# A change to a kernel

A Trainium2 kernel in raw Bass. Each change is traced through the code before it is run; then its result is given, and at the end why.

## The inputs

The reference program's inputs, by name, type and shape:

~~~text
x: float32 [2, 1024, 256]
ctx_1024: float32 [2, 154, 256]
g_xattn: float32 [4]
g_ffn: float32 [4]
L0_xattn_Wq: float32 [256, 256]
L0_xattn_Wk: float32 [256, 256]
L0_xattn_Wv: float32 [256, 256]
L0_xattn_gru_wih: float32 [768, 256]
L0_xattn_gru_whh: float32 [768, 256]
L0_xattn_gru_bih: float32 [768]
L0_xattn_gru_bhh: float32 [768]
L0_xattn_slot_norm_w: float32 [256]
L0_xattn_input_norm_w: float32 [256]
L0_ffn_packed_weight: int32 [16384]
L0_ffn_weight_scale: float32 [1]
L0_ffn_bias: float32 [256]
L1_xattn_wq: float32 [256, 256]
L1_xattn_bq: float32 [256]
L1_xattn_wk: float32 [256, 256]
L1_xattn_bk: float32 [256]
L1_xattn_wv: float32 [256, 256]
L1_xattn_bv: float32 [256]
L1_xattn_wo: float32 [256, 256]
L1_xattn_bo: float32 [256]
L1_ffn_weight: float32 [256, 256]
L1_ffn_aux_weight1: float32 [256, 256]
L1_ffn_aux_weight2: float32 [256, 256]
L1_ffn_bias: float32 [256]
L2_xattn_Wq: float32 [256, 256]
L2_xattn_bq: float32 [256]
L2_xattn_Wk: float32 [256, 256]
L2_xattn_bk: float32 [256]
L2_xattn_Wv: float32 [256, 256]
L2_xattn_bv: float32 [256]
L2_xattn_Wo: float32 [256, 256]
L2_xattn_bo: float32 [256]
L2_ffn_Wr: float32 [8, 256]
L2_ffn_br: float32 [8]
L2_ffn_W1: float32 [8, 1024, 256]
L2_ffn_b1: float32 [8, 1024]
L2_ffn_W2: float32 [8, 256, 1024]
L2_ffn_b2: float32 [8, 256]
L3_xattn_Wq: float32 [256, 256]
L3_xattn_bq: float32 [256]
L3_xattn_Wk: float32 [256, 256]
L3_xattn_bk: float32 [256]
L3_xattn_Wv: float32 [256, 256]
L3_xattn_bv: float32 [256]
L3_ffn_router_w: float32 [32, 256]
L3_ffn_router_bias: float32 [32]
L3_ffn_gate_w: float32 [32, 128, 256]
L3_ffn_up_w: float32 [32, 128, 256]
L3_ffn_down_w: float32 [32, 256, 128]
L3_ffn_sgate_w: float32 [512, 256]
L3_ffn_sup_w: float32 [512, 256]
L3_ffn_sdown_w: float32 [256, 512]
~~~

## The kernel

This version passes the check below. Parts that the changes do not touch are left out, as marked.

~~~python
import itertools
from contextlib import ExitStack
import concourse.bass as bass
from concourse import mybir
F32 = mybir.dt.float32
BF16 = mybir.dt.bfloat16
I32 = mybir.dt.int32
U32 = mybir.dt.uint32
ALU = mybir.AluOpType
ACT = mybir.ActivationFunctionType
AX = mybir.AxisListType
P = 128
B, S, D, M = 2, 1024, 256, 154
C = D // P
T = B * S // P
GT = 4
GN = GT * P
# ... lines 18 to 25 left out
E4, K4, F4 = 32, 4, 128
NT4 = K4 * T + E4
NQ = NT4 // 4
REGION = T
SPARE = E4 * REGION
EX = 12
DX = D + EX
# ... lines 33 to 39 stand in the diff
NEWTON = 3
class Chain:
    def __init__(self, eng, sem, per_turn=0, turn=0):
        self.eng, self.sem, self.n = eng, sem, 0
        self.base, self.per_turn = turn * per_turn, per_turn
    def step(self, ins):
        ins.then_inc(self.sem, 1)
        self.n += 1
# ... lines 48 to 53 left out
        self.sem, self.base, n = sem, {}, 0
# ... lines 55 to 57 left out
    def at(self, stage, n):
        return self.sem, self.base[stage] + n
class Alternate:
    def __init__(self, even, odd):
        self.series = even, odd
    def of(self, stage):
        return self.series[stage % 2].sem
    def at(self, stage, n):
        return self.series[stage % 2].at(stage, n)
def weight(ap):
    return ap.rearrange("(c p) n -> p c n", p=P)
def build(nc, d, out, last_stage):
    ctx = ExitStack()
    with ctx:
        def sb(name, shape, dt=F32):
            return ctx.enter_context(nc.sbuf_tensor(name, shape, dt))
        def sem(name):
            return ctx.enter_context(nc.semaphore(name))
        def series(name, totals):
            return Series(sem(name), totals)
        psum = ctx.enter_context(nc.psum_tensor("psum", [P, 8, 512], F32))
        bank = [psum[:, i] for i in range(8)]
        x_tok = sb("x_tok", [P, T, D])
        ident = sb("ident", [P, P])
# ... lines 82 to 84 left out
        arena = sb("arena", [P, 32768])
        used = [0]
# ... lines 87 to 92 left out
        xn = sb("xn", [P, G, GT, DX])
# ... lines 94 to 144 left out
        used[0] = 0
# ... lines 146 to 172 left out
        scale_ln = sb("scale_ln", [P, G, GT])
        pidx = sb("pidx", [P, 2], I32)
        pcol = sb("pcol", [P, 1])
        side = sb("side", [P, 4608])
# ... lines 177 to 184 stand in the diff
        yout = side[:, 3592:4104].rearrange("p (u n) -> p u n", u=2)
# ... lines 186 to 195 stand in the diff
        kpT6 = carve(C * BM).rearrange("p (c n) -> p c n", c=C)
        kq6 = carve(C * BM).rearrange("p (c n) -> p c n", c=C)
        bias6 = carve(BM)
        bq6 = carve(C * P).rearrange("p (c n) -> p c n", c=C)
        vals6 = carve(B * D).rearrange("p (b n) -> p b n", b=B)
        vals6R = carve(B * D).rearrange("p (b n) -> p b n", b=B)
        sc6 = carve(2 * GT * M).rearrange("p (u t m) -> p u t m", u=2, t=GT)
# ... lines 203 to 212 stand in the diff
        wr7 = side[:, 4224:4224 + C * E4].rearrange("p (c n) -> p c n", c=C)
        br7 = side[:, 4288:4288 + E4]
# ... lines 215 to 230 stand in the diff
        iota_e = sb("iota_e", [P, 32])
        iota_n = sb("iota_n", [P, 96])
        zeros = sb("zeros", [P, DX])
        route = {}
        for s_, E_, K_, NT_, region in ((5, E2, 1, NT2, xq[:].rearrange("p u n -> p (u n)").bitcast(F32)),
                                      (7, E4, K4, NT4, arena[:, TAIL:TAIL + 2172])):
            at = [0]
            def part(cols, dt=F32):
                r = region[:, at[0]:at[0] + cols]
                at[0] += cols
                return r if dt is F32 else r.bitcast(dt)
            TT = T if s_ == 5 else GT
            route[s_] = dict(
                E=E_, K=K_, NT=NT_,
# ... lines 245 to 247 left out
                index_f=part(TT * K_).rearrange("p (t k) -> p t k", k=K_),
                hot=part(TT * K_ * E_ // 2, BF16).rearrange("p (t k e) -> p t k e", t=TT, k=K_),
                any_hot=part(TT * E_ // 2, BF16).rearrange("p (t e) -> p t e", t=TT),
                earlier=part((T + 1) * E_ // 2, BF16).rearrange("p (t e) -> p t e", t=T + 1),
                place=part(TT * E_).rearrange("p (t e) -> p t e", t=TT),
                picked=(part(T * E_).rearrange("p (t e) -> p t e", t=T) if s_ == 5 else
                        part(GT * 2 * E4).rearrange("p (t k e) -> p t k e", t=GT, k=2)),
                slot=part(T * K_).rearrange("p (t k) -> p t k", k=K_),
                slot_i=part(T * K_, I32).rearrange("p (t k) -> p t k", k=K_),
# ... lines 257 to 263 stand in the diff
                route[5] |= dict(start=part(2 * E_))
            else:
                route[7] |= dict(share=part(GT * K_).rearrange("p (t k) -> p t k", k=K_), total=part(GT),
                                 gap_b=part(P // 2, BF16), rowid=part(NT_), unused_row=part(NT_), first_row=part(NT_, I32))
            assert at[0] <= region.shape[1], at[0]
        SLOTS = 2 * G
        ZEROINGS = 1 + (SPARE + 1 + 63) // 64
        r7 = route[7]
# ... lines 272 to 295 left out
        def slot(n):
            count = iter(range(16))
# ... lines 298 to 303 left out
            def ahead(*op):
# ... lines 305 to 387 left out
        cvec_ready = series("cvec_ready", {l: 1 for l in range(2)})
# ... lines 389 to 393 left out
        rows_summed = sem("rows_summed")
        ln_ready = {s: sem(f"ln_ready{s}") for s in (3, 4, 6, 7)}
        route_consts = sem("route_consts")
# ... lines 397 to 402 stand in the diff
        count_done, tiles_ready, start_done, passed_ready, expert_done, expert_ready = (
# ... lines 404 to 418 stand in the diff
         qgate_ready, qhid_ready, qhidT_ready, w7_loaded) = (
            sem(k) for k in ("shares_shifted", "shares_exp", "shared_hid", "shared_done", "shared_added", "shared_down",
# ... lines 421 to 427 stand in the diff
        scored6, scores_read6, max_ready6, exp_ready6, turned6, main_copied6, rest_copied6, pv_done6 = (
            sem(k) for k in ("scored6", "scores_read6", "max_ready6", "exp_ready6", "turned6", "main_copied6",
                             "rest_copied6", "pv_done6"))
# ... lines 431 to 433 left out
        xn_ready = Alternate(series("xn_ready_even", {s: G for s in (0, 2, 4, 6)}), series("xn_ready_odd", {s: G for s in (1, 3, 5, 7)}))
        turned = series("turned", {0: G * C, 1: G * C, 5: G * C, 6: 2 * G * C})
        xnT_ready = series("xnT_ready", {0: G * C, 1: G * C, 5: G * C, 6: 2 * G * C})
# ... lines 437 to 456 left out
        gate_done = {k: sem(f"gate_{k}_done") for k in ("hn", "r", "z", "xn")}
        gate_read = {k: sem(f"gate_{k}_read") for k in ("hn", "r", "z", "xn")}
# ... lines 459 to 466 left out
        def route_constants_gpsimd(pool):
            pool.memset(zeros[:], 0.0).then_inc(route_consts, 1)
            pool.memset(ones_bf[:], 1.0).then_inc(route_consts, 1)
# ... lines 470 to 529 left out
        def hot_vector(dve, ch, g):
# ... lines 531 to 533 left out
                dve.memset(r["earlier"][:, 0], 0.0).then_inc(earlier_ready.sem, 1)
            dve.wait_ge(*logits_done.at(7, g + 1))
            dve.tensor_tensor(r["logits"], logit_bank.rearrange("p (t e) -> p t e", t=GT),
                              br7.unsqueeze(1).broadcast_to([P, GT, E4]), ALU.add).then_inc(logits_read.sem, 1)
# ... lines 538 to 563 left out
                dve.tensor_tensor(r["earlier"][:, n + 1], r["earlier"][:, n], r["any_hot"][:, t],
                                  ALU.add).then_inc(earlier_ready.sem, 1)
# ... lines 566 to 590 left out
        def tiles_vector(dve, ch):
# ... lines 592 to 596 left out
            ch.step(dve.tensor_copy(r["count"][0:E4, 0:1], r["count_i"][0:E4, 1:2]))
            ch.settle()
            ch.step(dve.tensor_scalar(r["count"][0:E4, 2:3], r["count"][0:E4, 0:1], -1.0, float(REGION), ALU.mult, ALU.add))
            ch.settle()
            ch.step(dve.tensor_scalar(r["gap_b"][0:E4], ones[0:E4], r["count"][0:E4, 2:3], None, ALU.mult))
            dve.tensor_scalar(r["tiles_b"][0:E4], ones[0:E4], r["count"][0:E4, 0:1], None, ALU.mult).then_inc(tiles_ready.sem, 1)
# ... lines 603 to 605 left out
            ch.step(dve.tensor_copy(r["count"][0:E4, 1:2], bank[4][0:E4, 128:129]))
            ch.settle()
            dve.tensor_scalar(r["passed"][0:E4], iota_n[0:E4, 0:NT4], r["count"][0:E4, 1:2], None,
                              ALU.is_ge).then_inc(passed_ready.sem, 1)
        def rows_vector(dve, ch):
# ... lines 611 to 621 left out
            ch.step(dve.tensor_copy(r["expert"][0:1, 0:NQ], quad[:, :, 0]))
            ch.settle()
            dve.tensor_scalar(rowid, rowid, pcol[:], None, ALU.add).then_inc(expert_ready.sem, 1)
        def route_tensor(pe, s, wr, wr_loaded, free):
            r = route[s]
            E = r["E"]
# ... lines 628 to 640 left out
            pe.wait_ge(*earlier_ready.at(s, T))
            pe.wait_ge(*hot_ready.at(s, G))
            for n in range(T):
                dst = bank[4][:, n * E:(n + 1) * E]
                ins = pe.matmul(dst, before[:], r["any_hot"][:, n], start=True, stop=(n == 0))
                if n:
                    ins = pe.matmul(dst, ones_bf[:], r["earlier"][:, n], start=False, stop=True)
            ins.then_inc(ranks_done.sem, 1)
            pe.matmul(bank[5][0:E, 0:1], r["earlier"][:, T], ones_bf[:, 0:1], start=True, stop=True).then_inc(count_done.sem, 1)
            pe.wait_ge(*tiles_ready.at(s, 1))
            pe.matmul(bank[6][:, 0:E], r["tiles_b"][0:E], upto[0:E, 0, 0:E], start=True, stop=True)
# ... lines 652 to 658 stand in the diff
                if g >= 2:
                    act.wait_ge(*logits_done.at(s, g - 1))
                copy_turned(act, s, g, place(s, g))
        def route_vector(dve, ch, s, br):
            r = route[s]
            E, K, NT = r["E"], r["K"], r["NT"]
            dve.wait_ge(route_consts, 7)
            for g in range(G):
                ts_ = slice(g * GT, (g + 1) * GT)
                dve.wait_ge(*logits_done.at(s, g + 1))
                dve.tensor_tensor(r["logits"][:, ts_], bank[2 + g % 2][:, 0:GT * E].rearrange("p (t e) -> p t e", t=GT),
                                  br.unsqueeze(1).broadcast_to([P, GT, E]), ALU.add).then_inc(logits_read.sem, 1)
# ... lines 671 to 692 left out
                        ins = dve.tensor_tensor(r["earlier"][:, n + 1], r["earlier"][:, n], r["any_hot"][:, n], ALU.add)
                    else:
                        ins = dve.tensor_copy(r["earlier"][:, 1], r["any_hot"][:, 0])
                    ins.then_inc(earlier_ready.sem, 1)
            dve.wait_ge(*count_done.at(s, 1))
            ch.step(dve.tensor_scalar(r["count_i"][0:E, 0:1], bank[5][0:E, 0:1], P - 1.0, None, ALU.add))
            ch.settle()
            ch.step(dve.tensor_scalar(r["count_i"][0:E, 1:2], r["count_i"][0:E, 0:1], 7, None, ALU.arith_shift_right))
            ch.settle()
            ch.step(dve.tensor_copy(r["count"][0:E, 0:1], r["count_i"][0:E, 1:2]))
            ch.settle()
            dve.tensor_scalar(r["tiles_b"][0:E], ones[0:E], r["count"][0:E, 0:1], None, ALU.mult).then_inc(tiles_ready.sem, 1)
            dve.wait_ge(*start_done.at(s, 1))
# ... lines 706 to 712 stand in the diff
                                             bank[4][:, 0:T * E].rearrange("p (t e) -> p t e", t=T), ALU.mult, ALU.add))
            ch.settle()
            for k in range(K):
                ch.step(dve.tensor_tensor(r["picked"], r["hot"][:, :, k], r["place"], ALU.mult))
# ... lines 717 to 726 left out
            dve.tensor_copy(r["expert"][0:1], r["expert_f"][0:1]).then_inc(expert_ready.sem, 1)
        def scatter_gpsimd(pool):
# ... lines 729 to 731 left out
            for n in range(T):
                pool.indirect_dma_start(xs5, bass.IndirectOffsetOnAxis(route[5]["slot_i"][:, n, 0:1].bitcast(U32), 0),
                                        xn[:, n // GT, n % GT, 0:D5], None).then_inc(scattered.sem, 16)
        def scatter7_gpsimd(pool, g):
            pool.wait_ge(*slots_ready.at(7, g + 1))
            for t in range(GT):
                n = g * GT + t
                for k in range(K4):
                    pool.indirect_dma_start(xs7, bass.IndirectOffsetOnAxis(r7["slot_i"][:, n, k:k + 1].bitcast(U32), 0),
                                            xn[:, g, t], None).then_inc(scattered.sem, 16)
                if t < GT - 1:
                    pool.wait_ge(*scattered.at(7, 16 * K4 * (n + 1)))
# ... lines 744 to 775 left out
        def share_scalar(act, g):
            act.wait_ge(shares_shifted, g + 1)
            act.activation(route[7]["share"], route[7]["share"], ACT.Exp).then_inc(shares_exp, 1)
# ... lines 779 to 781 left out
        def shared_gate_vector(dve, ch, k):
# ... lines 783 to 789 left out
            dve.scalar_tensor_tensor(hshared[:, h], tanh_s[:, k % 2], 0.5, up, ALU.mult, ALU.mult).then_inc(shared_hid, 1)
        def shared_add_vector(dve, g):
            for half in range(2):
                dve.wait_ge(shared_down, 2 * g + half + 1)
                t0 = g * GT + 2 * half
                xs = x_tok[:, t0:t0 + 2].rearrange("p t d -> p (t d)")
                dve.scalar_tensor_tensor(xs, bank[6 + half], gain(7), xs, ALU.mult, ALU.add).then_inc(shared_added, 1)
# ... lines 797 to 802 left out
        def quads_sync(sp):
            def load(q, u):
                for t in range(4):
                    row = sp.value_load(first_row[0:1, bass.ds(4 * q + t, 1)], min_val=0, max_val=SPARE * P)
                    sp.dma_start(qin[:, u, t], xs7[bass.ds(row, P), :]).then_inc(in_loaded[u].sem, 16)
            sp.wait_ge(*expert_ready.at(7, 1))
            sp.wait_ge(*scattered.at(7, T * K4 * 16))
# ... lines 810 to 812 left out
            sp.dma_start(DW[:, 24:32], d["down"][24 * F4:32 * F4].rearrange("(e p) n -> p e n", p=P)).then_inc(w7_loaded, 16)
            def step(q, u):
                sp.wait_ge(*in_turned.at(7, 2 * (q + 1)))
                sp.wait_ge(selected7, q + 1)
                load(q + 2, u)
# ... lines 818 to 820 left out
            for u in range(2):
                sp.wait_ge(*sent[u].at(7, NQ // 2 * 64))
# ... lines 823 to 826 left out
        def quads_tensor(pe):
# ... lines 828 to 831 left out
            def turn_in(u, turn):
                pe.wait_ge(*in_loaded[u].at(7, 64 * turn + 64))
                for c in range(C):
                    for t in range(4):
                        ins = pe.transpose(bank[c][:, t * P:(t + 1) * P], qin[:, u, t, c * P:(c + 1) * P], ident[:])
                    ins.then_inc(in_turned.sem, 1)
            def hidden(q, u, experts):
                pe.wait_ge(*inT_ready.at(7, 2 * q + 2))
                for t, e in enumerate(experts):
# ... lines 841 to 847 stand in the diff
                pe.wait_ge(qhid_ready, q + 1)
                for t in range(4):
                    ins = pe.transpose(bank[4][:, t * P:(t + 1) * P], qhid[:, u, t], ident[:])
                ins.then_inc(hidden_turned.sem, 1)
            def output(q, u, experts, first=False):
                if not first:
                    pe.wait_ge(*out_ready.at(7, q))
                pe.wait_ge(qhidT_ready, q + 1)
                for t, e in enumerate(experts):
                    ins = pe.matmul(bank[6 + t // 2][:, (t % 2) * D:(t % 2 + 1) * D], qhidT[:, u, t * P:(t + 1) * P],
                                    arena[:, bass.ds(e * D + DOWN0, D)], start=True, stop=True)
                ins.then_inc(out_done.sem, 1)
            def step(q, now):
                u = q % 2
                ahead = experts_of(q + 1)
                hidden(q + 1, 1 - u, ahead)
                turn_in(u, q // 2 + 1)
                output(q, u, now, q == 0)
                turn_hidden(q + 1, 1 - u)
                return ahead
# ... lines 868 to 870 left out
            now = experts_of(0)
# ... lines 872 to 875 left out
            for q in range(NQ - 2):
                now = step(q, now)
            ahead = experts_of(NQ - 1)
# ... lines 879 to 882 left out
        def quads_scalar(act):
            def copy_in(q, u):
                for c in range(C):
                    act.wait_ge(*in_turned.at(7, 2 * q + c + 1))
                    act.activation(qinT[:, u, c], bank[c], ACT.Copy).then_inc(inT_ready.sem, 1)
            def tanh_gate(q, u):
                act.wait_ge(*hidden_done.at(7, q + 1))
                gate = psum[:, 2:4].rearrange("p b (t w n) -> p (b t) w n", t=2, w=2)[:, :, 0]
                act.activation(qtanh[:, u], gate, ACT.Tanh, scale=0.5).then_inc(qtanh_ready, 1)
            def copy_hidden(q, u):
                act.wait_ge(*hidden_turned.at(7, q + 1))
                act.activation(qhidT[:, u], bank[4], ACT.Copy).then_inc(qhidT_ready, 1)
# ... lines 895 to 905 left out
        def quads_vector(dve):
            up = psum[:, 2:4].rearrange("p b (t w n) -> p (b t) w n", t=2, w=2)[:, :, 1]
            gate = psum[:, 2:4].rearrange("p b (t w n) -> p (b t) w n", t=2, w=2)[:, :, 0]
            def hidden(q, u):
                dve.wait_ge(qtanh_ready, q + 1)
                dve.scalar_tensor_tensor(qtanh[:, u], qtanh[:, u], 1.0, gate, ALU.add, ALU.mult).then_inc(qgate_ready, 1)
                dve.wait_ge(qgate_ready, q + 1)
                dve.scalar_tensor_tensor(qhid[:, u], qtanh[:, u], 0.5, up, ALU.mult, ALU.mult).then_inc(qhid_ready, 1)
            def select(q, u, turn):
                dve.wait_ge(*in_loaded[u].at(7, 64 * turn + 64))
                extras = qin[:, u, :, D:]
                four = slice(4 * q, 4 * q + 4) if isinstance(q, int) else bass.ds(q * 4, 4)
                dve.tensor_tensor(mine[:, u], extras[:, :, 0:K4], rowid[:, four].unsqueeze(2).broadcast_to([P, 4, K4]), ALU.is_equal).then_inc(chosen_ready, 1)
                dve.wait_ge(*chosen.at(7, 4 * q + 1))
                dve.tensor_tensor(picked7[:, u], extras[:, :, K4:].rearrange("p t (w k) -> p t w k", w=2),
                                  mine[:, u].unsqueeze(2).broadcast_to([P, 4, 2, K4]), ALU.mult).then_inc(chosen_ready, 1)
                dve.wait_ge(*chosen.at(7, 4 * q + 2))
                dve.tensor_reduce(weight_row[:, u], picked7[:, u], AX.X, ALU.add).then_inc(chosen_ready, 1)
                dve.wait_ge(*chosen.at(7, 4 * q + 3))
                dve.scalar_tensor_tensor(no_token[:, u], weight_row[:, u, :, 1], 0.0, unused_row[:, four], ALU.is_equal,
                                         ALU.mult).then_inc(chosen_ready, 1)
                dve.wait_ge(*chosen.at(7, 4 * q + 4))
                dve.sem_inc(selected7, 1)
            def copy_out(q, u):
                dve.wait_ge(selected7, q + 1)
                dve.tensor_tensor(row_i[:, u], no_token[:, u], weight_row[:, u, :, 1], ALU.add)
                dve.wait_ge(*out_done.at(7, q + 1))
                for t in range(4):
                    ins = dve.tensor_scalar(qout[:, u, t * D:(t + 1) * D], bank[6 + t // 2][:, (t % 2) * D:(t % 2 + 1) * D],
                                            weight_row[:, u, t, 0:1], None, ALU.mult)
                ins.then_inc(out_ready.sem, 1)
# ... lines 937 to 946 left out
            for j in range(1, NQ // 2 - 1):
                hidden(2 * j + 1, 1)
                dve.wait_ge(*sent[0].at(7, 64 * j))
# ... lines 950 to 952 left out
                dve.wait_ge(*sent[1].at(7, 64 * j))
# ... lines 954 to 956 left out
            for u in range(2):
                dve.wait_ge(*sent[u].at(7, 64 * (NQ // 2 - 1)))
                copy_out(NQ - 2 + u, u)
        def scatter_out_gpsimd(pool):
            for q in range(NQ):
                u = q % 2
                pool.wait_ge(*out_ready.at(7, q + 1))
                for t in range(4):
                    pool.indirect_dma_start(ys7, bass.IndirectOffsetOnAxis(row_i[:, u, t:t + 1].bitcast(U32), 0),
                                            qout[:, u, t * D:(t + 1) * D], None).then_inc(sent[u].sem, 16)
        def combine7_vector(dve, ch):
            dve.wait_ge(shared_added, 2 * G)
            ch.settle()
            for g in range(G):
                dve.wait_ge(*gathered_in[g].at(7, 16))
                xs = x_tok[:, g * GT:(g + 1) * GT]
                for k in range(K4):
                    ins = dve.tensor_tensor(xs, xs, gathered7[:, g * GT:(g + 1) * GT, k], ALU.add)
                    if k < K4 - 1:
# ... lines 976 to 984 stand in the diff
            def step(q, u):
# ... lines 986 to 997 stand in the diff
        def expert_tiles_tensor(pe):
            ex = route[5]["expert"]
            def turn_in(u, turn):
                pe.wait_ge(*in_loaded[u].at(5, 16 * turn + 16))
# ... lines 1002 to 1053 stand in the diff
            def copy_in(i, u):
                act.wait_ge(*in_turned.at(5, i + 1))
                act.activation(xinT[:, u], bank[0][:, 0:C * P], ACT.Copy).then_inc(inT_ready.sem, 1)
            def rectify(i, u):
# ... lines 1058 to 1081 stand in the diff
                    dve.wait_ge(*out_ready.at(5, i - 1))
                dve.wait_ge(*in_loaded[u].at(5, 16 * turn + 16))
                dve.scalar_tensor_tensor(token_row5[:, u:u + 1], xin[:, u, D:D + 1], rowid5[:, one], xin[:, u, D + 1:D + 2],
                                         ALU.is_equal, ALU.mult).then_inc(chosen.sem, 1)
                dve.wait_ge(*chosen.at(5, i + 1))
                dve.scalar_tensor_tensor(no_token5[:, u:u + 1], token_row5[:, u:u + 1], 0.0, unused_row5[:, one],
                                         ALU.is_equal, ALU.mult).then_inc(selected5, 1)
            def copy_out(i, u):
                dve.wait_ge(selected5, i + 1)
                dve.tensor_tensor(row_i5[:, u:u + 1], token_row5[:, u:u + 1], no_token5[:, u:u + 1], ALU.add)
                e = dve.value_load(ex[0:1, bass.ds(i, 1)], min_val=0, max_val=E2 - 1)
                dve.wait_ge(*out_done.at(5, i + 1))
                dve.tensor_tensor(yout[:, u], bank[6 + u][:, 0:D], b2row[:, bass.ds(e * D, D)], ALU.add).then_inc(out_ready.sem, 1)
            dve.wait_ge(w5_loaded, 4 * 16)
# ... lines 1096 to 1125 stand in the diff
                pool.wait_ge(*out_ready.at(5, i + 1))
                pool.indirect_dma_start(ys5, bass.IndirectOffsetOnAxis(row_i5[:, u:u + 1].bitcast(U32), 0), yout[:, u],
                                        None).then_inc(sent[u].sem, 16)
        def combine_parts(dve, ch, g):
# ... lines 1130 to 1136 left out
        def single_context_tensor(pe):
            pe.wait_ge(max_found, 3)
            pe.wait_ge(*inT_ready.at(5, NT2))
            pe.wait_ge(*out_ready.at(5, NT2))
            pe.transpose(bank[0][0:3, 0:P], max6[:, 0:3], ident[:]).then_inc(max_turned, 1)
# ... lines 1142 to 1175 left out
        def single_context_vector(dve, ch):
# ... lines 1177 to 1185 left out
            dve.tensor_scalar(max6[0:3, 4:7], ident[0:3, 0:3], max6[0:3, 3:4], None, ALU.mult).then_inc(max_diag, 1)
# ... lines 1187 to 1306 left out
        def single_vector(dve, ch):
            def scores(g):
# ... lines 1309 to 1311 left out
                for half in range(2):
                    dve.wait_ge(scored6, 2 * g + half + 1)
# ... lines 1314 to 1507 left out
        def shift_parts_gpsimd(pool, n):
            u = n % 2
            part = lambda k: neg_bf.rearrange("p t (j q) -> p t j q", j=4)[:, :, :, 4 * k:4 * k + 4]
# ... lines 1511 to 1515 left out
            pool.tensor_copy(part(0), neg[:, u]).then_inc(neg_split, 1)
            pool.wait_ge(neg_split, 5 * n + 1)
            pool.tensor_tensor(neg_left[:, 0], neg[:, u], part(0), ALU.subtract).then_inc(neg_split, 1)
            pool.wait_ge(neg_split, 5 * n + 2)
            pool.tensor_copy(part(1), neg_left[:, 0]).then_inc(neg_split, 1)
            pool.wait_ge(neg_split, 5 * n + 3)
            pool.tensor_tensor(neg_left[:, 1], neg_left[:, 0], part(1), ALU.subtract).then_inc(neg_split, 1)
            pool.wait_ge(neg_split, 5 * n + 4)
            pool.tensor_copy(part(2), neg_left[:, 1]).then_inc(neg_split, 1)
# ... lines 1525 to 1531 left out
        def context_slots_tensor(pe):
# ... lines 1533 to 1553 left out
            half = 3 * D // 2
# ... lines 1555 to 1573 left out
        def slot_iterations_tensor(pe):
# ... lines 1575 to 1589 left out
            def turn(it):
# ... lines 1591 to 1595 left out
                for q in range(G):
# ... lines 1597 to 1600 left out
                    elif q == 2:
# ... lines 1602 to 1604 left out
                        pe.wait_ge(gate_read["xn"], it * 8 + 8)
# ... lines 1606 to 1635 left out
                def input_part(q, o):
# ... lines 1637 to 1641 left out
                    if j >= 1:
                        pe.wait_ge(gate_read["xn"], it * 8 + 8 + j)
# ... lines 1644 to 1648 left out
                    for gate, k in enumerate(("r", "z", "xn")):
                        cols = slice(gate * D + o * P, gate * D + (o + 1) * P)
                        gate_block(k, cols, [vWs[:, b]], [e_main[:, b, n0:n0 + GN]], False, True).then_inc(gate_done[k], 1)
# ... lines 1652 to 1760 left out
        def mha_tensor(pe):
            def fill(op):
                r = ring[op]
                if r >= 2:
                    by = emptied_by[r - 2]
                    pe.wait_ge(ring_emptied[by], emptied_by[:r - 1].count(by))
# ... lines 1767 to 1902 left out
        def context_slots_scalar(act):
# ... lines 1904 to 1918 left out
            half = 3 * D // 2
# ... lines 1920 to 1928 left out
        def slot_iterations_scalar(act):
            act.wait_ge(c_rms, 4)
            def turn(it):
# ... lines 1932 to 1949 left out
                def candidate(q, o):
                    j = 2 * q + o
                    act.wait_ge(gate_read["xn"], it * 8 + 8 + j + 1)
# ... lines 1953 to 1969 left out
        def ternary_scalar(act):
            for g in range(G):
                if g >= 2:
                    act.wait_ge(*project_ready.at(1, g - 1))
                for c in range(C):
                    act.wait_ge(*turned.at(1, g * C + c + 1))
                    act.activation(qT[:, g % 2, c, 0:GN], bank[c].bitcast(BF16)[:, 0:GN], ACT.Copy).then_inc(xnT_ready.sem, 1)
# ... lines 1977 to 2035 left out
        def mha_scalar(act):
# ... lines 2037 to 2046 left out
            def shift(n):
                src = filled(("shift", n))
                act.activation(negT[:, n % 2], src.bitcast(BF16)[:, 0:GN], ACT.Copy).then_inc(ring_emptied["scalar"], 1)
# ... lines 2050 to 2097 left out
        def slot_iterations_vector(dve):
            steps = sem("slot_steps")
            def turn(it):
# ... lines 2101 to 2155 left out
                def argument(q, o):
# ... lines 2157 to 2160 left out
                    dve.wait_ge(gate_done["xn"], it * 8 + j + 1)
                    dve.tensor_tensor(cand[:, o], bank[7][:], gate_u[:, o], ALU.add).then_inc(gate_read["xn"], 1)
                def new_slots(q, o):
# ... lines 2164 to 2167 left out
                    dve.wait_ge(gate_done["xn"], it * 8 + 2 * q + 2)
# ... lines 2169 to 2367 left out
        def _(sp):
# ... lines 2369 to 2373 left out
            for k, name in enumerate(("wq0", "wk0", "wv0")):
                sp.dma_start(wqkv0[:, k], weight(d[name])).then_inc(w0_loaded, 16)
            sp.dma_start(wih, weight(d["wih"])).then_inc(w0_loaded, 16)
            sp.dma_start(whh, weight(d["whh"])).then_inc(w0_loaded, 16)
            sp.dma_start(vec0[:, 0:8], d["vec0"].rearrange("p (v c) -> p v c", c=C)).then_inc(w0_loaded, 16)
            sp.dma_start(packed[:], weight(d["packed"])).then_inc(w1_loaded, 16)
# ... lines 2380 to 2382 left out
            for k, name in enumerate(("tri_wT", "tri_a1T", "tri_a2")):
                sp.dma_start(wtri[:, k], weight(d[name])).then_inc(w3_loaded, 16)
            if last_stage >= 5:
                sp.wait_ge(route_consts, 1)
                sp.dma_start(xs5.rearrange("(t p) d -> p t d", p=P),
                             zeros[:, 0:D5].unsqueeze(1).broadcast_to([P, NT2, D5])).then_inc(zeroed, 16)
# ... lines 2389 to 2392 left out
            if last_stage >= 2:
                sp.wait_ge(*x_done.at(0, G))
                for l in range(2):
                    for k, name in enumerate(("wq", "wk", "wv", "wo")):
                        sp.dma_start(wmha[:, l, k], weight(d[f"{name}{l + 1}"])).then_inc(wmha_loaded[l], 16)
                    sp.dma_start(vmha[:, l], d[f"vec{l + 1}"].rearrange("p (v c) -> p v c", c=C)).then_inc(wmha_loaded[l], 16)
            if last_stage >= 5:
# ... lines 2400 to 2402 left out
                sp.dma_start(b1col, d["b1"]).then_inc(w5_loaded, 16)
                sp.dma_start(wr5, weight(d["wr5"])).then_inc(w5_loaded, 16)
                sp.dma_start(wr7, weight(d["wr7"])).then_inc(wr7_loaded, 16)
# ... lines 2406 to 2412 stand in the diff
                sp.wait_ge(*out_done.at(5, NT2))
                for k, name in enumerate(("wk6", "wv6", "wq6")):
                    sp.dma_start(w6[:, k], weight(d[name])).then_inc(w6_loaded, 16)
                sp.dma_start(vec6, d["vec6"].rearrange("p (v c) -> p v c", c=C)).then_inc(w6_loaded, 16)
                combined5_sync(sp)
            if last_stage >= 7:
                sp.wait_ge(*x_done.at(5, G))
                sp.dma_start(sgate, weight(d["sgate"])).then_inc(ws_loaded, 16)
                sp.dma_start(sup, weight(d["sup"])).then_inc(ws_loaded, 16)
                sp.dma_start(sdown, weight(d["sdown"])).then_inc(ws_loaded, 16)
                for k in range(4):
                    sp.dma_start(GU[:, 8 * k:8 * k + 8].rearrange("p e c n -> p (e c) n"),
                                 d["gate_up"][8 * k * D:8 * (k + 1) * D].rearrange("(e p) n -> p e n", p=P)).then_inc(w7_loaded, 16)
                    if k < 3:
                        sp.dma_start(DW[:, 8 * k:8 * k + 8],
                                     d["down"][8 * k * F4:8 * (k + 1) * F4].rearrange("(e p) n -> p e n", p=P)).then_inc(w7_loaded, 16)
# ... lines 2429 to 2435 left out
        def _(pool):
# ... lines 2437 to 2446 left out
            pool.tensor_copy(ident_bf[:], ident[:]).then_inc(consts_made, 1)
# ... lines 2448 to 2472 left out
            if last_stage >= 7:
                pool.iota(xn[:].rearrange("p g t d -> p (g t) d")[:, :, D + 2 * K4:], [[K4 * P, T], [1, K4]], base=1,
                          channel_multiplier=K4, allow_small_or_imprecise_dtypes=True).then_inc(rowid_made, 1)
# ... lines 2476 to 2482 left out
        def _(pe):
# ... lines 2484 to 2501 left out
            if last_stage >= 7:
                quads_tensor(pe)
                pe.wait_ge(*out_ready.at(7, NQ))
# ... lines 2505 to 2557 left out
def kernel(**inputs):
# ... lines 2559 to 2563 left out
    T_ = lambda w: np.ascontiguousarray(w.T)
# ... lines 2565 to 2573 left out
    lay |= {
        "packed": T_(a["L0_ffn_packed_weight"].reshape(D // 4, D)),
        "wscale": a["L0_ffn_weight_scale"], "row1": a["L0_ffn_bias"],
        "row2": a["L1_xattn_bo"], "row4": a["L2_xattn_bo"], "row6": a["L3_xattn_bv"], "row3": a["L1_ffn_bias"],
        "tri_wT": T_(a["L1_ffn_weight"]), "tri_a1T": T_(a["L1_ffn_aux_weight1"]), "tri_a2": a["L1_ffn_aux_weight2"],
        "wq1": a["L1_xattn_wq"], "wk1": a["L1_xattn_wk"], "wv1": a["L1_xattn_wv"], "wo1": a["L1_xattn_wo"],
        "wq2": T_(a["L2_xattn_Wq"]), "wk2": T_(a["L2_xattn_Wk"]), "wv2": T_(a["L2_xattn_Wv"]), "wo2": T_(a["L2_xattn_Wo"]),
        "vec1": columns(a["L1_xattn_bq"], a["L1_xattn_bk"], a["L1_xattn_bv"], a["L1_xattn_bv"]),
# ... lines 2582 to 2588 stand in the diff
    }
    lay |= {
        "wk6": a["L3_xattn_Wk"], "wv6": a["L3_xattn_Wv"], "wq6": T_(a["L3_xattn_Wq"]),
        "vec6": columns(a["L3_xattn_bq"], a["L3_xattn_bk"]),
    }
    lay |= {
        "gate_up": np.concatenate([a["L3_ffn_gate_w"].transpose(0, 2, 1), a["L3_ffn_up_w"].transpose(0, 2, 1)], 2).reshape(E4 * D, 2 * F4),
        "down": a["L3_ffn_down_w"].transpose(0, 2, 1).reshape(E4 * F4, D),
# ... lines 2597 to 2606 left out
~~~

## The check

Each version is built for the chip and then run in the instruction-level simulator with its race detector on. The run must end, and the outputs must be finite and agree with the reference within bounds. A version can fail by a data race, a semaphore race, a deadlock, NaN or inf, wrong values, a read of memory that it has not written, or a refusal by the build. The simulator fills memory that was never written with NaN and refuses most reads of bytes that still belong to an earlier tile.

## Change 1, to the kernel above

~~~diff
--- before.py
+++ after.py
@@ -33,7 +33,7 @@
 D5 = D + 4
 FS = K4 * F4
 E2, F2 = 8, 1024
-NT2 = T + E2
+NT2 = T + E2 - 1
 ROUND = 1.5 * 2 ** 23
 LN_EPS, RMS_EPS = 1e-5, 1e-6
 RSQRT_MAGIC = 0x5F3759DF
@@ -177,8 +177,8 @@
         wtri = side[:, 0:3 * C * D].rearrange("p (w c n) -> p w c n", w=3, c=C)
         wtri12 = side[:, 1536:2560].rearrange("p (w c n) -> p w c n", w=2, c=C)
         tri_out = side[:, 2560:4608].rearrange("p (u n) -> p u n", u=2)
-        W1 = arena[:, 0:E2 * C * F2].rearrange("p (e n) -> p e n", e=E2)
-        W2 = arena[:, E2 * C * F2:].rearrange("p (e n) -> p e n", e=E2)
+        W1 = arena[:, 8192:8192 + 2 * C * F2].rearrange("p (u n) -> p u n", u=2)
+        W2 = arena[:, 16384:].rearrange("p (e n) -> p e n", e=E2)
         b2row = side[:, 0:E2 * D]
         xin = side[:, 2560:2560 + 2 * D5].rearrange("p (u n) -> p u n", u=2)
         xinT = side[:, 3080:3592].rearrange("p (u n) -> p u n", u=2)
@@ -186,10 +186,9 @@
         b1col = side[:, 4104:4104 + E2 * F2 // P]
         wr5 = side[:, 4168:4168 + C * E2].rearrange("p (c n) -> p c n", c=C)
         br5 = side[:, 4184:4184 + E2]
-        hpre = xn[:].rearrange("p g t d -> p (g t d)")[:, 0:2048].rearrange("p (u n) -> p u n", u=2)
         hact = xn[:].rearrange("p g t d -> p (g t d)")[:, 2048:4096].rearrange("p (u n) -> p u n", u=2)
         gathered5 = side[:, 0:T * D].rearrange("p (k d) -> p k d", d=D)
-        used[0] = 24576
+        used[0] = 0
         w6 = carve(3 * C * D).rearrange("p (w c n) -> p w c n", w=3, c=C)
         vec6 = carve(2 * C).rearrange("p (v c) -> p v c", c=C)
         max6 = carve(16)
@@ -203,10 +202,9 @@
         probs6T = carve(2 * GN).rearrange("p (u n) -> p u n", u=2)
         probs6R = carve(2 * GN).rearrange("p (u n) -> p u n", u=2)
         col6 = carve(2 * 4 * GT).rearrange("p (u k t) -> p u k t", u=2, k=4)
-        GU = arena[:, 0:E4 * C * 2 * F4].rearrange("p (e c n) -> p e c n", e=E4, c=C)
-        DOWN0 = E4 * C * 2 * F4
+        GU0, DOWN0, TAIL = 16384, 8192, 0
+        GU = arena[:, GU0:GU0 + E4 * C * 2 * F4].rearrange("p (e c n) -> p e c n", e=E4, c=C)
         DW = arena[:, DOWN0:DOWN0 + E4 * D].rearrange("p (e n) -> p e n", e=E4)
-        TAIL = DOWN0 + E4 * D
         sgate = side[:, 0:C * FS].rearrange("p (c n) -> p c n", c=C)
         sup = side[:, C * FS:2 * C * FS].rearrange("p (c n) -> p c n", c=C)
         sdown = side[:, 2 * C * FS:2 * C * FS + FS // P * D].rearrange("p (h n) -> p h n", n=D)
@@ -215,16 +213,16 @@
         tanh_s = sc6[:].rearrange("p u t m -> p u (t m)")[:, :, 0:GN]
         xnT7 = [xq[:].rearrange("p u n -> p (u n)").bitcast(F32).rearrange("p (c n) -> p c n", c=C)] + [
             region.rearrange("p (c n) -> p c n", c=C)
-            for region in (arena[:, TAIL - 2048:TAIL - 1024], arena[:, TAIL - 1024:TAIL], side[:, 3200:4224])]
-        hshared = arena[:, 30184:30184 + 2048].rearrange("p (h n) -> p h n", n=GN)
+            for region in (arena[:, GU0 - 2048:GU0 - 1024], arena[:, GU0 - 1024:GU0], side[:, 3200:4224])]
+        hshared = arena[:, 5608:5608 + 2048].rearrange("p (h n) -> p h n", n=GN)
         xn_flat = xn[:].rearrange("p g t d -> p (g t d)")
         qin = xn_flat[:, 0:8 * DX].rearrange("p (u t d) -> p u t d", u=2, t=4)
         qinT = xn_flat[:, 8 * DX:8 * DX + 2048].rearrange("p (u c n) -> p u c n", u=2, c=C)
         qout = xnT[:].rearrange("p u c n -> p (u c n)").rearrange("p (u n) -> p u n", u=2)
-        qtanh = arena[:, 28672:29696].rearrange("p (u t n) -> p u t n", u=2, t=4)
-        qhid = arena[:, 29696:30720].rearrange("p (u t n) -> p u t n", u=2, t=4)
-        qhidT = arena[:, 30720:31744].rearrange("p (u n) -> p u n", u=2)
-        gathered7 = arena[:, 0:T * K4 * D].rearrange("p (t k d) -> p t k d", t=T, k=K4)
+        qtanh = arena[:, 4096:5120].rearrange("p (u t n) -> p u t n", u=2, t=4)
+        qhid = arena[:, 5120:6144].rearrange("p (u t n) -> p u t n", u=2, t=4)
+        qhidT = arena[:, 6144:7168].rearrange("p (u n) -> p u n", u=2)
+        gathered7 = arena[:, GU0:GU0 + T * K4 * D].rearrange("p (t k d) -> p t k d", t=T, k=K4)
         before = sb("before", [P, P], BF16)
         upto = sb("upto", [P, 2, 32], BF16)
         ones_bf = sb("ones_bf", [P, P], BF16)
@@ -257,7 +255,7 @@
                 count=part(4),
                 count_i=part(2, I32),
                 tiles_b=part(P // 2, BF16),
-                passed=part(NT_ // 2, BF16),
+                passed=part((NT_ + 1) // 2, BF16),
                 expert=part(NT_, I32) if s_ == 7 else sb(f"expert{s_}", [1, NT_], I32)[:],
                 expert_f=part(NT_) if s_ == 7 else sb(f"expert_f{s_}", [1, NT_])[:])
             if s_ == 5:
@@ -397,6 +395,7 @@
         zeroed = sem("zeroed")
         w5_loaded = sem("w5_loaded")
         expert5_loaded = sem("expert5_loaded")
+        w1_tile = [sem(f"w1_tile{u}") for u in range(2)]
         logits_done, logits_read, hot_ready = (series(k, {s: G for s in (5, 7)}) for k in ("logits_done", "logits_read", "hot_ready"))
         earlier_ready = series("earlier_ready", {5: T, 7: T + 1})
         ranks_done, slots_ready = (series(k, {5: 1, 7: G}) for k in ("ranks_done", "slots_ready"))
@@ -404,15 +403,16 @@
             series(k, {s: 1 for s in (5, 7)}) for k in (
                 "count_done", "tiles_ready", "start_done", "passed_ready", "expert_done", "expert_ready"))
         scattered = series("scattered", {5: 16 * T, 7: 16 * T * 4})
-        in_loaded = [series(f"in_loaded{u}", {5: 8 * NT2, 7: 32 * NQ}) for u in range(2)]
+        in_loaded = [series(f"in_loaded{u}", {5: 16 * ((NT2 + 1 - u) // 2), 7: 32 * NQ}) for u in range(2)]
         rowid_made = sem("rowid_made")
         selected5, selected7 = sem("selected5"), sem("selected7")
         chosen = series("chosen_ready", {5: NT2, 7: 4 * NQ})
         chosen_ready = chosen.sem
         in_turned, inT_ready = (series(k, {5: NT2, 7: 2 * NQ}) for k in ("in_turned", "inT_ready"))
-        hidden_done, out_done, out_ready = (series(k, {5: NT2, 7: NQ}) for k in ("hidden_done", "out_done", "out_ready"))
-        hidden_turned = series("hidden_turned", {5: 2 * NT2, 7: NQ})
-        hpre_copied, h_act = sem("hpre_copied"), sem("h_act")
+        hidden_done = series("hidden_done", {5: 2 * NT2, 7: NQ})
+        out_done, out_ready = (series(k, {5: NT2, 7: NQ}) for k in ("out_done", "out_ready"))
+        hidden_turned = series("hidden_turned", {7: NQ})
+        h_act = sem("h_act")
         extras5_ready, rowid5_made = (sem(k) for k in ("extras5_ready", "rowid5_made"))
         gathered_in = [series(f"gathered_in{g}", {s: 16 for s in (5, 7)}) for g in range(G)]
         (shares_shifted, shares_exp, shared_hid, shared_done, shared_added, shared_down, shared_tanh, qtanh_ready,
@@ -421,7 +421,7 @@
                              "shared_tanh", "qtanh_ready", "qgate_ready", "qhid_ready", "qhidT_ready", "w7_loaded"))
         ws_loaded = sem("ws_loaded")
         wr7_loaded = sem("wr7_loaded")
-        sent = [series(f"sent{u}", {5: 16 * NT2 // 2, 7: 16 * 4 * NQ // 2}) for u in range(2)]
+        sent = [series(f"sent{u}", {5: 16 * ((NT2 + 1 - u) // 2), 7: 16 * 4 * NQ // 2}) for u in range(2)]
         w6_loaded, max_found, max_turned, max_diag, max_spread, w6_rounded, kp_done, kp_ready, ctx6_done, ctx6_ready = (
             sem(k) for k in ("w6_loaded", "max_found", "max_turned", "max_diag", "max_spread", "w6_rounded", "kp_done",
                              "kp_ready", "ctx6_done", "ctx6_ready"))
@@ -652,7 +652,7 @@
             pe.matmul(bank[6][0:E, E:E + 1], upto[0:E, 1, 0:E], r["tiles_b"][0:E, 0:1], start=True,
                       stop=True).then_inc(start_done.sem, 1)
             pe.wait_ge(*passed_ready.at(s, 1))
-            pe.matmul(bank[7][0:1, 0:r["NT"]], ones_bf[0:E, 0:1], r["passed"][0:E], start=True,
+            pe.matmul(bank[7][0:1, 0:r["NT"]], ones_bf[0:E, 0:1], r["passed"][0:E, 0:r["NT"]], start=True,
                       stop=True).then_inc(expert_done.sem, 1)
         def route_scalar(act, s):
             for g in range(G):
@@ -706,7 +706,7 @@
             ch.step(dve.tensor_copy(r["start"][:, 0:E], bank[6][:, 0:E]))
             ch.step(dve.tensor_copy(r["count"][0:E, 1:2], bank[6][0:E, E:E + 1]))
             ch.settle()
-            dve.tensor_scalar(r["passed"][0:E], iota_n[0:E, 0:NT], r["count"][0:E, 1:2], None,
+            dve.tensor_scalar(r["passed"][0:E, 0:NT], iota_n[0:E, 0:NT], r["count"][0:E, 1:2], None,
                               ALU.is_ge).then_inc(passed_ready.sem, 1)
             dve.wait_ge(*ranks_done.at(s, 1))
             ch.step(dve.scalar_tensor_tensor(r["place"], r["start"][:, 0:E].unsqueeze(1).broadcast_to([P, T, E]), float(P),
@@ -841,7 +841,7 @@
                     for c in range(C):
                         ins = pe.matmul(bank[2 + t // 2][:, (t % 2) * 2 * F4:(t % 2 + 1) * 2 * F4],
                                         qinT[:, u, c, t * P:(t + 1) * P],
-                                        arena[:, bass.ds(e * (C * 2 * F4) + c * 2 * F4, 2 * F4)],
+                                        arena[:, bass.ds(e * (C * 2 * F4) + (GU0 + c * 2 * F4), 2 * F4)],
                                         start=(c == 0), stop=(c == C - 1))
                 ins.then_inc(hidden_done.sem, 1)
             def turn_hidden(q, u):
@@ -976,9 +976,17 @@
                         ch.step(ins)
                         ch.settle()
                 ins.then_inc(x_done.of(7), 1)
+        def hidden_bank(u, half):
+            return bank[2 + 2 * u + half]
         def expert_tiles_sync(sp):
             def load(i, u):
                 sp.dma_start(xin[:, u], xs5[bass.ds(i * P, P), :]).then_inc(in_loaded[u].sem, 16)
+            def load_weight(i, u):
+                e = sp.value_load(route[5]["expert"][0:1, bass.ds(i, 1)], min_val=0, max_val=E2 - 1)
+                sp.dma_start(W1[:, u], d["W1"][bass.ds(e * P, P), :]).then_inc(w1_tile[u], 16)
+            sp.wait_ge(*expert_ready.at(5, 1))
+            load_weight(0, 0)
+            load_weight(1, 1)
             sp.wait_ge(*scattered.at(5, T * 16))
             load(0, 0)
             load(1, 1)
@@ -986,12 +994,15 @@
                 sp.wait_ge(*in_turned.at(5, q + 1))
                 sp.wait_ge(selected5, q + 1)
                 load(q + 2, u)
-            with sp.Fori(0, NT2 // 2 - 1) as j:
+                sp.wait_ge(*hidden_done.at(5, 2 * q + 2))
+                load_weight(q + 2, u)
+            with sp.Fori(0, (NT2 - 3) // 2) as j:
                 step(2 * j, 0)
                 step(2 * j + 1, 1)
+            step(NT2 - 3, 0)
         def combined5_sync(sp):
             for u in range(2):
-                sp.wait_ge(*sent[u].at(5, NT2 // 2 * 16))
+                sp.wait_ge(*sent[u].at(5, 16 * ((NT2 + 1 - u) // 2)))
             for g in range(G):
                 sp.dma_start(gathered5[:, g * GT:(g + 1) * GT],
                              ys5[1 + g * GN:1 + (g + 1) * GN].rearrange("(t p) d -> p t d", p=P)).then_inc(gathered_in[g].sem, 16)
@@ -1002,52 +1013,42 @@
                 for c in range(C):
                     ins = pe.transpose(bank[0][:, c * P:(c + 1) * P], xin[:, u, c * P:(c + 1) * P], ident[:])
                 ins.then_inc(in_turned.sem, 1)
-            def hidden(i, u, e):
+            def hidden(i, u, turn):
                 pe.wait_ge(*inT_ready.at(5, i + 1))
-                for h in range(2):
+                pe.wait_ge(w1_tile[u], 16 * turn + 16)
+                for k in range(8):
                     for c in range(C):
-                        ins = pe.matmul(bank[2 + h], xinT[:, u, c * P:(c + 1) * P],
-                                        W1[:, e, c * F2 + h * 512:c * F2 + h * 512 + 512] if isinstance(e, int) else
-                                        arena[:, bass.ds(e * (C * F2) + (c * F2 + h * 512), 512)],
-                                        start=(c == 0), stop=(c == C - 1))
-                ins.then_inc(hidden_done.sem, 1)
-            def turn_hidden(i, u):
-                pe.wait_ge(hpre_copied, i + 1)
-                for k in range(8):
-                    ins = pe.transpose(bank[4 + k // 4][:, k % 4 * P:(k % 4 + 1) * P], hpre[:, u, k * P:(k + 1) * P], ident[:])
+                        ins = pe.matmul(hidden_bank(u, k // 4)[:, k % 4 * P:(k % 4 + 1) * P],
+                                        W1[:, u, c * F2 + k * P:c * F2 + (k + 1) * P],
+                                        xinT[:, u, c * P:(c + 1) * P], start=(c == 0), stop=(c == C - 1))
                     if k % 4 == 3:
-                        ins.then_inc(hidden_turned.sem, 1)
+                        ins.then_inc(hidden_done.sem, 1)
             def output(i, u, e):
                 pe.wait_ge(h_act, (i + 1) * 2)
                 for k in range(8):
                     ins = pe.matmul(bank[6 + u][:, 0:D], hact[:, u, k * P:(k + 1) * P],
-                                    arena[:, bass.ds(e * (8 * D) + (E2 * C * F2 + k * D), D)], start=(k == 0), stop=(k == 7))
+                                    arena[:, bass.ds(e * (8 * D) + (16384 + k * D), D)], start=(k == 0), stop=(k == 7))
                 ins.then_inc(out_done.sem, 1)
             def expert_of(i):
                 return pe.value_load(ex[0:1, bass.ds(i, 1)], min_val=0, max_val=E2 - 1)
             pe.wait_ge(*expert_ready.at(5, 1))
             pe.wait_ge(*logits_read.at(5, G))
             pe.wait_ge(*slots_ready.at(5, 1))
-            pe.wait_ge(expert5_loaded, 2 * E2 * 16)
+            pe.wait_ge(expert5_loaded, E2 * 16)
             def step(i, u, turn):
-                now, ahead = expert_of(i), expert_of(i + 1)
-                hidden(i + 1, 1 - u, ahead)
+                hidden(i + 1, 1 - u, turn - 1 + u)
                 turn_in(u, turn)
-                output(i, u, now)
-                turn_hidden(i + 1, 1 - u)
+                output(i, u, expert_of(i))
             turn_in(0, 0)
-            hidden(0, 0, expert_of(0))
+            hidden(0, 0, 0)
             turn_in(1, 0)
-            turn_hidden(0, 0)
             step(0, 0, 1)
-            with pe.Fori(0, NT2 // 2 - 2) as j:
+            with pe.Fori(0, (NT2 - 3) // 2) as j:
                 step(2 * j + 1, 1, j + 1)
                 step(2 * j + 2, 0, j + 2)
-            step(NT2 - 3, 1, NT2 // 2 - 1)
-            hidden(NT2 - 1, 1, expert_of(NT2 - 1))
-            output(NT2 - 2, 0, expert_of(NT2 - 2))
-            turn_hidden(NT2 - 1, 1)
-            output(NT2 - 1, 1, expert_of(NT2 - 1))
+            hidden(NT2 - 1, 0, NT2 // 2)
+            output(NT2 - 2, 1, expert_of(NT2 - 2))
+            output(NT2 - 1, 0, expert_of(NT2 - 1))
         def expert_tiles_scalar(act):
             ex = route[5]["expert"]
             act.wait_ge(*expert_ready.at(5, 1))
@@ -1058,24 +1059,23 @@
                 e = act.value_load(ex[0:1, bass.ds(i, 1)], min_val=0, max_val=E2 - 1)
                 for k in range(8):
                     if k % 4 == 0:
-                        act.wait_ge(*hidden_turned.at(5, 2 * i + k // 4 + 1))
-                    ins = act.activation(hact[:, u, k * P:(k + 1) * P], bank[4 + k // 4][:, k % 4 * P:(k % 4 + 1) * P],
+                        act.wait_ge(*hidden_done.at(5, 2 * i + k // 4 + 1))
+                    ins = act.activation(hact[:, u, k * P:(k + 1) * P], hidden_bank(u, k // 4)[:, k % 4 * P:(k % 4 + 1) * P],
                                          ACT.Relu, bias=b1col[:, bass.ds(e * 8 + k, 1)])
                     if k % 4 == 3:
                         ins.then_inc(h_act, 1)
             copy_in(0, 0)
             copy_in(1, 1)
             rectify(0, 0)
-            with act.Fori(0, NT2 // 2 - 1) as j:
+            with act.Fori(0, (NT2 - 3) // 2) as j:
                 for u in range(2):
                     copy_in(2 * j + u + 2, u)
                     rectify(2 * j + u + 1, 1 - u)
-            rectify(NT2 - 1, 1)
+            copy_in(NT2 - 1, 0)
+            rectify(NT2 - 2, 1)
+            rectify(NT2 - 1, 0)
         def expert_tiles_vector(dve):
             ex = route[5]["expert"]
-            def copy_hidden(i, u):
-                dve.wait_ge(*hidden_done.at(5, i + 1))
-                dve.tensor_copy(hpre[:, u], psum[:, 2:4].rearrange("p b n -> p (b n)")).then_inc(hpre_copied, 1)
             def select(i, u, turn):
                 one = slice(i, i + 1) if isinstance(i, int) else bass.ds(i, 1)
                 if not isinstance(turn, int) or turn:
@@ -1096,30 +1096,27 @@
             dve.wait_ge(*expert_ready.at(5, 1))
             dve.wait_ge(*scattered.at(5, T * 16))
             def steps(j):
-                copy_hidden(2 * j + 1, 1)
                 dve.wait_ge(*sent[0].at(5, 16 * j))
                 copy_out(2 * j, 0)
                 select(2 * j + 2, 0, j + 1)
-                copy_hidden(2 * j + 2, 0)
                 dve.wait_ge(*sent[1].at(5, 16 * j))
                 copy_out(2 * j + 1, 1)
                 select(2 * j + 3, 1, j + 1)
             dve.wait_ge(rowid5_made, 2)
             select(0, 0, 0)
             select(1, 1, 0)
-            copy_hidden(0, 0)
-            copy_hidden(1, 1)
             copy_out(0, 0)
             select(2, 0, 1)
-            copy_hidden(2, 0)
             copy_out(1, 1)
             select(3, 1, 1)
-            with dve.Fori(1, NT2 // 2 - 1) as j:
+            with dve.Fori(1, (NT2 - 3) // 2) as j:
                 steps(j)
-            copy_hidden(NT2 - 1, 1)
-            for u in range(2):
-                dve.wait_ge(*sent[u].at(5, 16 * (NT2 // 2 - 1)))
-                copy_out(NT2 - 2 + u, u)
+            for i in range(NT2 - 3, NT2):
+                u, turn = i % 2, i // 2
+                dve.wait_ge(*sent[u].at(5, 16 * turn))
+                copy_out(i, u)
+                if i + 2 < NT2:
+                    select(i + 2, u, turn + 1)
         def scatter_out5_gpsimd(pool):
             for i in range(NT2):
                 u = i % 2
@@ -2406,7 +2403,6 @@
                 sp.dma_start(br7, d["br7"].partition_broadcast(P)).then_inc(wr7_loaded, 16)
                 sp.wait_ge(*x_done.at(4, G))
                 for e in range(E2):
-                    sp.dma_start(W1[:, e].rearrange("p (c n) -> p c n", c=C), weight(d["W1"][e * D:(e + 1) * D])).then_inc(expert5_loaded, 16)
                     sp.dma_start(W2[:, e].rearrange("p (k n) -> p k n", n=D), weight(d["W2"][e * F2:(e + 1) * F2])).then_inc(expert5_loaded, 16)
                 expert_tiles_sync(sp)
             if last_stage >= 6:
@@ -2582,7 +2578,7 @@
         "vec2": columns(a["L2_xattn_bq"], a["L2_xattn_bk"], a["L2_xattn_bv"], a["L2_xattn_bv"]),
     }
     lay |= {
-        "W1": T_(a["L2_ffn_W1"].reshape(E2 * F2, D)).reshape(D, E2, F2).transpose(1, 0, 2).reshape(E2 * D, F2),
+        "W1": T_(a["L2_ffn_W1"].reshape(E2 * F2, D)).reshape(C, P, E2, F2).transpose(2, 1, 0, 3).reshape(E2 * P, C * F2),
         "W2": a["L2_ffn_W2"].transpose(0, 2, 1).reshape(E2 * F2, D),
         "b1": T_(a["L2_ffn_b1"].reshape(-1, P)), "b2": a["L2_ffn_b2"].reshape(-1),
         "wr5": T_(a["L2_ffn_Wr"]), "br5": a["L2_ffn_br"],
~~~

### Trace

1. The hunks in order.
   - `NT2` goes from 16+8=24 to 23.
   - `W1` becomes two 2048-column slots at arena 8192..12288; `W2` sits at 16384..32768.
   - `hpre` goes. The stage 6 carve base moves from 24576 to 0.
   - `GU0, DOWN0, TAIL = 16384, 8192, 0`. `xnT7`, `hshared`, `qtanh`, `qhid`, `qhidT` and `gathered7` move.
   - `passed` is rounded up to 12 words and sliced to `NT`.
   - Semaphores: `w1_tile[u]` is added, `hpre_copied` goes, and the `in_loaded`, `sent`, `hidden_done` and `hidden_turned` totals change.
   - Routing matmul and compare are sliced. The stage 7 gate/up address gains `GU0`.
   - Stage 5 loops on SP, PE, ACT and DVE are rewritten. Hidden results go to banks 2,3 (u=0) and 4,5 (u=1).
   - The bulk W1 load goes, and the host W1 layout changes.

2. Are 23 tiles enough? The tile count is the sum of ceil(n_e/128) over 8 experts with total 2048, at most (2048+8*127)/128 = 23.9, so 23. Every scattered row stays below 23*128 = 2944.

3. Odd `NT` in `passed`: 24 bf16 are allocated and 23 written by `r["passed"][0:E, 0:NT]`; the matmul reads `0:r["NT"]` into `bank[7][0:1, 0:23]`. Both sides have 23. In stage 7 (96+1)//2 = 48 words hold 96 values, as its unsliced compare needs.

4. Arena map in stages 5 and 6. Carve from 0: 1536+4+16+616+616+308+256+512+512+1232 = 5608, where `probs6T` starts. Two blocks of 1024 reach 7656, and `col6` ends at 7688, below the W1 slots at 8192. `hshared` at 5608 was 30184-24576, the same relative place. W2 ends at 16384+8*2048 = 32768.

5. Arena map in stage 7. GU is 32*512 = 16384 columns from 16384, ending at 32768. DW is 8192 columns from 8192, ending at 16384. The `xnT7` blocks at 14336..16384 are exactly DW experts 24..31, loaded separately by the later `DW[:, 24:32]` line. `qtanh` 4096, `qhid` 5120, `qhidT` 6144 and TAIL 0 all equal the old values less 24576. `gathered7` overlays all of GU, as before. The largest gate/up address is 31*512+16384+256+256 = 32768, in range.

6. Do the GU and DW loads hit live stage 5 or 6 data? They follow `sp.wait_ge(*x_done.at(5, G))`. Stage 6 lives below 7688, disjoint from both. W2 and W1 readers finished before the stage 5 result could be combined. `w6` at 0..1536 follows `out_done.at(5, NT2)`, and stage 5 no longer keeps anything there.

7. Host layout: `reshape(C, P, E2, F2).transpose(2, 1, 0, 3)` puts W1[d=c*128+p, e, f] at row e*128+p, column c*1024+f. The DMA takes rows `e*P` to `e*P+128`, 2048 columns, into `W1[:, u]`. The matmul has stationary `W1[:, u, c*F2+k*P...]` (d by f) and moving `xinT[:, u, c*P...]` (d by token), giving f on partitions and tokens on columns. That is what the removed transposes produced, and `b1col[:, e*8+k]` is a per-partition bias over f. The output matmul takes `hact` (f by token) with W2 at e*2048+16384+k*256, whose end is at most 32768.

8. PSUM groups: each k block starts at c=0 and ends at c=1 before the next block of the bank starts. The Trainium skill's PSUM page says the first-matmul flag clears written bits over the bank, not data. Finished blocks keep their sums, and no group is open when another starts.

9. SP loop by hand. Initial weights 0,1 and inputs 0,1. `Fori(0, 10)` runs steps 0..19, loading 2..21; `step(20, 0)` loads 22. Even loads: 12, so 192; odd: 11, so 176. These equal 16*((24-u)//2). The `w1_tile` counts are the same.

10. PE loop. `hidden(0,0,0)`; `step(0,0,1)` does hidden 1 with turn 1-1+0 = 0, turns in tile 2 and outputs 0. At j=0, `step(1,1,1)` does hidden 2 with turn 1 and turns in tile 3 at slot-1 turn 1. At j=4, step 9 does hidden 10 with turn 5 and step 10 does hidden 11 with turn 5. At j=9, step 19 does hidden 20 with turn 10 and turns in 21; step 20 does hidden 21 with turn 10 and turns in 22. The tail does hidden 22 with turn 11, wait 192, then outputs 21 and 22. Every tile appears once.

11. ACT: copies 0,1, rectify 0; j=0 gives copy 2, rectify 1, copy 3, rectify 2; j=9 ends with copy 21, rectify 20; the tail does copy 22, rectify 21 and 22. DVE: the prologue ends at select 3; j=1..9 covers copy_out 2..19 and select up to 21. The tail does copy_out 20, select 22, then copy_out 21 and 22, with `sent` waits 160, 160 and 176. Before tile 22, slot 0 has scattered 11 tiles, 176. The final SP waits are 192 and 176.

12. Can the new SP wait on `hidden_done` close a cycle? SP step q waits 2q+2 after issuing input q+2. PE needs input q+2 only in step q, after hidden(q+1). SP step q-1 before it needed hidden(q-1), already issued. PE hidden(q+2) in step q+1 needs weight q+2, which SP issues behind input q+2 and which needs hidden(q). For input 4, SP needs `selected5` 3, thus select(2), copy_out(0) and output(0), which PE step 0 issues before step 2. No cycle closes.

13. Is a W1 slot overwritten while read, or is its count ambiguous? `load_weight(q+2, u)` waits for hidden(q)'s second increment, on its last matmul. PE had waited for load q, so one DMA per `w1_tile` semaphore is in flight, which respects the DMA page's warning on shared semaphores. The first loads follow x_done of stage 4 and `expert_ready`, which also orders the SP register reads of `expert`.

14. `xinT` reuse: copy_in(i+2) waits `in_turned` i+3, raised after hidden(i) and hidden(i+1) in PE order; the TensorE page states matmuls complete in program order. `bank[0]` reuse: turn_in(i+2) follows hidden(i+1), which waited `inT_ready` i+2. Both hold.

15. Hidden bank reuse: hidden(i+2) follows output(i), which waited `h_act` 2(i+1), hence after both halves of rectify(i). ACT reads a half only after its `hidden_done` increment, when PE has moved to another bank. The `hact` slot: rectify(i) waits 2i+1, from hidden(i) in step i-1, behind output(i-2) in PE order. Closed.

16. First use of the banks: `logits_read` covers 2,3, `slots_ready` covers the ranks in 4, and `tiles_ready` follows the settled count read of bank 5. These waits precede `hidden(0,0,0)`. The first `hact` write follows `in_loaded`, which follows all 16 stage 5 scatters reading `xn`.

17. DVE neighbours after the copies go: copy_out waits `selected5` i+1 for `no_token5`; select(i) waits `out_ready` i-1 before rewriting `token_row5`; the `chosen` wait orders its own chain. No pair relied on a removed copy.

18. `expert5_loaded`: one DMA for each of 8 experts gives 128 = `E2 * 16`. The semaphore count rises by one net; the total is not printed. The sizes of `rowid5`, `unused_row5`, `xs5` and `ys5` are in left-out lines.

19. Weighing: no fault appears in the printed lines. The riskiest new access is the W1 slot refill by DMA during the loop, closed by `sp.wait_ge(*hidden_done.at(5, 2 * q + 2))`. Next is ACT's `hact` write, closed by PE completion order. The remaining doubt lies in unseen uses of an odd `NT2`. The forecast is a pass.

Verdict before the run: it passes the check (chance of passing: 89 in 100).

### Result

The version failed with a data race.

~~~text
PsumBankConflict: PSUM bank conflict (core 0): PE WRITE(psum) and the earlier DVE READ(psum) both use PSUM bank 7, partitions 0-31, and nothing orders them: the earlier instruction is DVE instruction #1342 and engine PE is only synchronized with DVE instructions through #1340.
Prior Instruction I-12535 : DVE TensorTensor out=[dt.float32@side_set+3848:[[4608, 128], [1, 256]]] in=[dt.float32@psum_set+3584:[[4096, 128], [1, 256]], dt.float32@side_set:R[DVE_tmp_12540][[4608, 128], [1, 256]]] op=AluOpType.add  update:S[out_ready]++1
Current Instruction I-4746 :  PE Matmult out=[dt.float32@psum_set+3584:[[4096, 128], [1, 256]]] in=[dt.float32@arena_set:R[PE_tmp_4744][[32768, 128], [1, 256]], dt.float32@xn_set+3072:[[4288, 128], [1, 128]]] start_tensor_calc=True stop_tensor_calc=False tile_size=(128, 128) tile_position=(0, 0) 
~~~

## Trying a fix

The message names bank 7: PE, in `output` for odd `u`, starts a product there while the earlier DVE read, #1342, into `yout` at side 3848 is unordered. PE knows DVE through #1340. In a step, `turn_in` of tile i+2 waits for an input whose load followed `selected5` i+1; `select(i)` had waited for `out_ready` i-1, so `output(i)` follows `copy_out(i-2)`. The tail turns nothing in. Its last such link, tile 22, covers `select(20)` and `copy_out(18)`, not `copy_out(19)`, before `output(21)`. Removing `turn_hidden` with its `hpre_copied` wait took the order that covered the tail. Tile 22 on bank 6 has the same gap with `copy_out(20)`. PE needs `out_ready` 20 and 21 before these outputs; the unrolled tail is the only place lacking them.

~~~diff
--- before.py
+++ after.py
@@ -1048,5 +1048,7 @@
                 step(2 * j + 2, 0, j + 2)
             hidden(NT2 - 1, 0, NT2 // 2)
+            pe.wait_ge(*out_ready.at(5, NT2 - 3))
             output(NT2 - 2, 1, expert_of(NT2 - 2))
+            pe.wait_ge(*out_ready.at(5, NT2 - 2))
             output(NT2 - 1, 0, expert_of(NT2 - 1))
         def expert_tiles_scalar(act):
~~~

Counts 20 and 21 are raised by `copy_out(19)` and `copy_out(20)`, the last reads of banks 7 and 6 before the tail's writes. Those copies need only outputs 19 and 20, already issued by PE, plus selections and earlier scatters, so no cycle closes. Later increments come from the same DVE sequence. No total or space changes. The remaining risk is a fault in later stages that this early stop hid. Chance of passing: 88 in 100.

The patched version passed the check.

The run confirms that the two waits together satisfy the check; the patched version was not run on a chip. The patch cures the fault: PE now waits for the reads of `copy_out(19)` and `copy_out(20)`. It gives up only the unsafe overlap. The message showed bank 7 alone, so the second wait rests on the code's count. One wait for 21 before both outputs would also do, but would hold `output(21)` back further.

## Why change 1 failed

The Trainium skill's PSUM page gives the rule: the hardware does not arbitrate between two engines on one bank and quadrant, so software must order them. Before the change, `pe.wait_ge(hpre_copied, i + 1)` did so, since DVE issued `copy_hidden(i)` after `copy_out(i-2)`. A chip could raise the collision, read wrong data or lose the old sum.

The trace in hindsight. Step 17 went wrong: "No pair relied on a removed copy." It looked only at DVE's own tiles. The removed wait in `turn_hidden` stood on PE, ahead of output(i), and protected banks 6 and 7 for every tile that reuses them, the last two included.

Step 15 tested reuse of the hidden banks and `hact`, and step 16 the first use of banks, but no step asked who frees `bank[6 + u]` before `start=(k == 0)` writes it again.

The tail is where that question bites: `hidden(NT2 - 1, 0, NT2 // 2)` waits on `inT_ready` and `w1_tile`, and the outputs wait on `h_act`, none of which brings a newer DVE read. Step 19's claim of no fault falls with this. Steps 9 to 11, which count the loops and the semaphores, hold.

To carry over. When a change removes a cross-engine wait, list every buffer and PSUM bank whose reuse that wait also ordered through queue order. Then test the reuse of each in the prologue, the loop and the peeled last tiles, where an indirect chain through later loads may have ended.
